# A change to a kernel

A Trainium2 kernel in Tile for eight cores. Each change is traced through the code before it is run; then its result is given, and at the end why.

## The inputs

From the reference program:

~~~python
kernel_name = 'mk_adaln_ffn_d1_seqx_r2_6b2e8a'
~~~

The reference program's inputs, by name, type and shape, before any split over the cores:

~~~text
x: bfloat16 [32, 128, 2048]
cond_128: bfloat16 [32, 128]
L0_cond_W0: bfloat16 [128, 128]
L0_cond_b0: bfloat16 [128]
L0_cond_W1: bfloat16 [128, 128]
L0_cond_b1: bfloat16 [128]
L0_cond_W2: bfloat16 [128, 8]
L0_cond_b2: bfloat16 [8]
L0_cond_weight: bfloat16 [8, 128, 128, 1]
L0_cond_bias_k: bfloat16 [8, 128]
L0_ffn_weight: bfloat16 [2048, 2048]
L0_ffn_bias: bfloat16 [2048]
L0_ffn_gate_w: bfloat16 [8, 2048]
L0_ffn_in_channel_scale: bfloat16 [8, 2048]
L0_ffn_out_channel_scale: bfloat16 [8, 2048]
~~~

## The kernel

This version passes the check below.

~~~python
import concourse.bass as bass
import concourse.tile as tile
from concourse import mybir
from concourse.masks import make_identity
from concourse.libnrt import PhysicalAddress
from concourse.kernels.custom_comms.operand import get_peer_info
from concourse.replica_groups import logical_to_physical_core_id
from contextlib import ExitStack
BF = mybir.dt.bfloat16
F32 = mybir.dt.float32
I8 = mybir.dt.int8
ACTF = mybir.ActivationFunctionType
ALU = mybir.AluOpType
AX = mybir.AxisListType
CORES = ("core_a", "core_b", "hbm")
def input_shard_spec():
    return {
        "x": (CORES, None, None),
        "cond_128": (CORES, None),
    }
def kernel(tc, ins, outs):
    nc = tc.nc
    out = outs[0].rearrange("b o h -> (b o) h")
    P = 128
    NB = 4
    H = 2048
    HC = H // P
    NJ = 4
    JW = 512
    SL = JW // 8
    E = 8
    NR = NJ * NB + 4
    NW = 8
    ND = 9
    G = 16
    HH = HC // 2
    x = ins["x"]
    W = ins["L0_ffn_weight"].rearrange("(j r q) h -> j r q h", j=NJ, r=8)
    ET = mybir.EngineType
    PE, POOL, ACT, DVE = ET.PE, ET.Pool, ET.Activation, ET.DVE
    with ExitStack() as ctx:
        const = ctx.enter_context(tc.tile_pool(name="const", bufs=1))
        work = ctx.enter_context(tc.tile_pool(name="work", bufs=2))
        ps_z = ctx.enter_context(tc.tile_pool(name="ps_z", bufs=2, space=bass.MemoryType.PSUM))
        ps_s = ctx.enter_context(tc.tile_pool(name="ps_s", bufs=2, space=bass.MemoryType.PSUM))
        ps_m = ctx.enter_context(tc.tile_pool(name="ps_m", bufs=4, space=bass.MemoryType.PSUM))
        recv = const.tile([P, NR - ND - NW, 7, JW], BF, name="recv")
        rx = nc.dram_tensor("rx_rounds", [7, ND, P, JW], BF)
        wt = const.tile([P, NJ, 2, 8, HH * SL], BF, name="wt")
        wi = const.tile([P, NJ, 2, 8, HH * SL], I8, name="wi")
        wts = const.tile([P, NJ, HC, SL], I8, name="wts")
        T1 = wi[:, 0].rearrange("p h r f -> p (h r f)").bitcast(BF).rearrange("p (r f) -> p r f", r=8)
        T2 = wi[:, 1].rearrange("p h r f -> p (h r f)").bitcast(BF).rearrange("p (r f) -> p r f", r=8)
        T4 = wi[:, 2].rearrange("p h r f -> p (h r f)").bitcast(BF).rearrange("p (r f) -> p r f", r=8)
        cc = ctx.enter_context(tc.collective(replica_groups=[list(range(8))], sems=2 * NJ + NR + 1,
                                             shared_outs=[recv[:], rx[:], wt[:], wi[:]]))
        sched = ExitStack()
        sched.enter_context(tc.manual_schedule(engines={PE, POOL, ACT, DVE}))
        def ctile(shape, dt, name):
            return const.tile(shape, dt, name=name)
        def column(v):
            return v.rearrange("(d o) -> d o", o=1)
        embT = ctile([P, NB], BF, "embT")
        W0 = ctile([P, P], BF, "W0")
        W1 = ctile([P, P], BF, "W1")
        W2 = ctile([P, E], BF, "W2")
        b01 = ctile([P, 2], BF, "b01")
        b0f = ctile([P, 1], F32, "b0f")
        b1f = ctile([P, 1], F32, "b1f")
        zero = ctile([P, 1], F32, "zero")
        warm = ctile([P, 2], F32, "warm")
        b2Pf = ctile([P, 1], F32, "b2Pf")
        b2 = ctile([P, E], BF, "b2")
        wkP = ctile([P, E, P], BF, "wkP")
        bkP = ctile([P, P], BF, "bkP")
        wn = ctile([P, H], BF, "wn")
        xs = [ctile([P, H], BF, f"x{b}") for b in range(NB)]
        fb = ctile([P, H], BF, "fb")
        sc = ctile([P, H], BF, "sc")
        oc = ctile([P, JW], BF, "oc")
        ident = ctile([P, P], BF, "ident")
        ones = ctile([P, P], BF, "ones")
        scr = xs[3]
        nc.vector.memset(scr[:, 0:JW], 0.0)
        nc.vector.memset(zero[:], 0.0)
        nc.vector.memset(ones[:], 1.0 / G)
        nc.vector.memset(bkP[:], 0.0)
        nc.vector.memset(sc[:], 0.0)
        us = [ctile([P, HC, P], BF, f"yT{b}") for b in range(NB)]
        wnb = [wn[:], us[NB - 1][:].rearrange("p c t -> p (c t)")]
        def load_w(j, eng, pid):
            k = j % 2
            eng.dma_start(out=wnb[j // 2][k * SL:(k + 1) * SL, :],
                          in_=W[j, bass.ds(pid, 1), :, :].rearrange("r q h -> (r q) h"))
        def load_fb(c0, c1):
            nc.gpsimd.dma_start(out=fb[:, c0:c1], in_=ins["L0_ffn_bias"][c0:c1].rearrange("(o k) -> o k", o=1)
                                .broadcast_to([P, c1 - c0]))
        half = H // 2
        nc.sync.dma_start(out=embT[:], in_=ins["cond_128"].rearrange("b d -> d b"),
                          allow_slow_non_contiguous=True)
        nc.scalar.dma_start(out=W0[:], in_=ins["L0_cond_W0"][:, :])
        nc.sync.dma_start(out=b01[:, 0:1], in_=column(ins["L0_cond_b0"]), allow_slow_non_contiguous=True)
        nc.scalar.dma_start(out=W1[:], in_=ins["L0_cond_W1"][:, :])
        nc.scalar.activation(warm[:, 0:1], zero[:], ACTF.Gelu)
        nc.sync.dma_start(out=b01[:, 1:2], in_=column(ins["L0_cond_b1"]), allow_slow_non_contiguous=True)
        nc.scalar.dma_start(out=xs[0][:, 0:half], in_=x[0, :, 0:half])
        pid_s = nc.sync.partition_id()
        load_w(0, nc.sync, pid_s)
        nc.scalar.dma_start(out=wkP[:], in_=ins["L0_cond_weight"].rearrange("k (g e) i u -> (k g) e (i u)", e=E))
        nc.sync.dma_start(out=xs[0][:, half:H], in_=x[0, :, half:H])
        nc.sync.dma_start(out=xs[1][:], in_=x[1])
        nc.gpsimd.dma_start(out=W2[:], in_=ins["L0_cond_W2"][:, :])
        nc.gpsimd.dma_start(out=b2[:], in_=ins["L0_cond_b2"].rearrange("(o k) -> o k", o=1).broadcast_to([P, E]))
        make_identity(nc, ident[:])
        nc.gpsimd.dma_start(out=bkP[:].rearrange("(k g) o -> k g o", g=G)[:, 0, :], in_=ins["L0_cond_bias_k"][:, :])
        nc.gpsimd.dma_start(out=sc[96:96 + E, :], in_=ins["L0_ffn_gate_w"][:, :])
        nc.gpsimd.dma_start(out=sc[0:E, :], in_=ins["L0_ffn_in_channel_scale"][:, :])
        nc.gpsimd.dma_start(out=sc[32:32 + E, :], in_=ins["L0_ffn_in_channel_scale"][:, :])
        for j in range(NJ):
            nc.gpsimd.dma_start(out=oc[32 * j:32 * j + E, :], in_=ins["L0_ffn_out_channel_scale"][:, j * JW:(j + 1) * JW])
        rpad, rT = [], []
        for i in range(2):
            rpad.append(ctile([P, 4, 32], BF, f"rpad{i}"))
            nc.gpsimd.memset(rpad[i][:], 0.0)
        for b in range(NB):
            rT.append(ctile([P, P], BF, f"rT{b}"))
        ob = [ctile([P, 2 * JW], BF, f"ob{t}") for t in range(NB)]
        Ss = [[ctile([P, HH, P], BF, f"S{i}{k}") for k in range(3)] for i in range(2)]
        pid_p = nc.gpsimd.partition_id()
        nc.vector.tensor_copy(b0f[:], b01[:, 0:1])
        nc.vector.tensor_copy(b1f[:], b01[:, 1:2])
        mask = ctile([P, G], BF, "mask")
        maskf = ctile([P, G], F32, "maskf")
        nc.vector.reduce_sum(maskf[:], ident[:].rearrange("p (k g) -> p g k", g=G), axis=AX.X)
        nc.vector.tensor_copy(mask[:], maskf[:])
        b2k = ctile([P, E], F32, "b2k")
        nc.vector.reduce_sum(b2k[:], ident[:].rearrange("p (k g) -> p k g", g=G), axis=AX.X)
        nc.vector.tensor_tensor(b2k[:], b2k[:], b2[:], ALU.mult)
        nc.vector.reduce_sum(b2Pf[:], b2k[:], axis=AX.X)
        W2r = ctile([P, E, G], BF, "W2r")
        nc.vector.tensor_copy(W2r[:], W2[:].unsqueeze(2).broadcast_to([P, E, G]))
        wps = ps_z.tile([P, JW], F32, name="wps", tag="z")
        def warm_pe(n, cols=JW):
            for _ in range(n):
                nc.tensor.matmul(wps[:, 0:cols], scr[:, 0:P], scr[:, 0:cols], start=True, stop=True)
        def mtile(name):
            return ps_m.tile([P, 512], F32, name=name, tag="m")
        def stile(name, shape, dt):
            return ps_s.tile(shape, dt, name=name, tag="s")
        warm_pe(5)
        h1p = mtile("h1p")
        nc.tensor.matmul(h1p[:, 0:NB], W0[:], embT[:], start=True, stop=True)
        h1 = ctile([P, NB], BF, "h1")
        nc.scalar.activation(h1[:], h1p[:, 0:NB], ACTF.Gelu, bias=b0f[:, 0:1])
        warm_pe(1)
        h2p = mtile("h2p")
        nc.tensor.matmul(h2p[:, 0:NB], W1[:], h1[:], start=True, stop=True)
        h2 = ctile([P, NB], BF, "h2")
        nc.scalar.activation(h2[:], h2p[:, 0:NB], ACTF.Gelu, bias=b1f[:, 0:1])
        nc.scalar.activation(warm[:, 1:2], zero[:], ACTF.Exp)
        warm_pe(2)
        attp = mtile("attp")
        lgTp = mtile("lgTp")
        for b in range(NB):
            nc.tensor.matmul(attp[:, b * E:(b + 1) * E], h2[:, b:b + 1].broadcast_to([P, P]), W2[:],
                             start=True, stop=True)
        nc.tensor.matmul(lgTp[:, 0:NB], W2r[:].rearrange("p k g -> p (k g)"), h2[:], start=True, stop=True)
        lg = ctile([P, NB, E], F32, "lg")
        nc.vector.tensor_tensor(lg[:], attp[:, 0:NB * E].rearrange("p (b k) -> p b k", k=E),
                                b2[:].unsqueeze(1).broadcast_to([P, NB, E]), ALU.add)
        mx = ctile([P, NB], F32, "mx")
        nc.vector.reduce_max(mx[:], lg[:], axis=AX.X)
        lgT = ctile([P, NB], F32, "lgT")
        nc.vector.scalar_tensor_tensor(lgT[:], lgTp[:, 0:NB], b2Pf[:, 0:1], mx[:], op0=ALU.add, op1=ALU.subtract)
        exT = ctile([P, NB], BF, "exT")
        nc.scalar.activation(exT[:], lgT[:], ACTF.Exp)
        sel = ctile([P, NB, G], BF, "sel")
        nc.vector.tensor_tensor(sel[:], mask[:].unsqueeze(1).broadcast_to([P, NB, G]),
                                exT[:].unsqueeze(2).broadcast_to([P, NB, G]), ALU.mult)
        def transpose_w(j):
            k = j % 2
            wp = stile("wp", [P, HC, SL], BF)
            for c in range(HC):
                nc.tensor.transpose(wp[:, c, :], wnb[j // 2][k * SL:(k + 1) * SL, c * P:(c + 1) * P],
                                    ident[k * SL:(k + 1) * SL, k * SL:(k + 1) * SL])
            for hh in range(2):
                cs = slice(hh * HH, (hh + 1) * HH)
                nc.scalar.activation(wts[:, j, cs, :], wp[:, cs, :], ACTF.Sign)
        def transpose_w23(h8):
            wp = stile("wp", [P, 8, P], BF)
            for c8 in range(8):
                c = 8 * h8 + c8
                nc.tensor.transpose(wp[:, c8, :], wnb[1][:, c * P:(c + 1) * P], ident[:])
            for j in (2, 3):
                nc.scalar.activation(wts[:, j, 8 * h8:8 * h8 + 8, :], wp[:, :, (j - 2) * SL:(j - 1) * SL], ACTF.Sign)
        def gather_w(j, hh):
            sem = cc.sems[2 * j + hh]
            cc.remote_dma_broadcast_einops(wi[:, j, hh], wts[:, j, hh * HH:(hh + 1) * HH, :].rearrange("p c q -> p (c q)"),
                                           remote_sem=sem, repeat="R p f -> S p R f")
            cc.wait_inc(sem, 16, acquire=[wi[:, j, hh]])
        def conv(eng, j, *quarters):
            for k in quarters:
                f = slice((k % 2) * (HH * SL // 2), (k % 2 + 1) * (HH * SL // 2))
                (nc.scalar.copy if eng is nc.scalar else eng.tensor_copy)(wt[:, j, k // 2, :, f], wi[:, j, k // 2, :, f])
        warm_pe(3)
        smp = mtile("smp")
        nc.tensor.matmul(smp[:, 0:NB], ones[:], exT[:], start=True, stop=True)
        rs = ctile([P, NB], F32, "rs")
        nc.vector.reciprocal(rs[:], smp[:, 0:NB])
        awp = ps_z.tile([P, E, NB * G], F32, name="awp", tag="z")
        for e in range(E):
            nc.tensor.matmul(awp[:, e, :], wkP[:, e, :], sel[:].rearrange("p b g -> p (b g)"), start=True, stop=True)
        aws = [ctile([P, P], BF, f"aw{b}") for b in range(NB)]
        def agg_evac(b):
            nc.vector.tensor_scalar(aws[b][:].rearrange("p (g e) -> p e g", e=E),
                                    awp[:].rearrange("p e (b g) -> p e b g", g=G)[:, :, b, :],
                                    rs[:, b:b + 1], None, op0=ALU.mult)
        att = ctile([P, NB], BF, "att")
        nc.vector.tensor_tensor(att[:], exT[:], rs[:], ALU.mult)
        agg_evac(0)
        abp = mtile("abp")
        for b in range(NB):
            nc.tensor.matmul(abp[:, b * P:(b + 1) * P], att[:, b:b + 1].broadcast_to([P, P]), bkP[:],
                             start=True, stop=True)
        ab = ctile([P, NB, P], F32, "ab")
        nc.vector.tensor_copy(ab[:].rearrange("p b t -> p (b t)"), abp[:])
        agg_evac(1)
        transpose_w(0)
        gather_w(0, 0)
        gather_w(0, 1)
        load_w(1, nc.gpsimd, pid_p)
        nc.gpsimd.dma_start(out=xs[2][:], in_=x[2])
        load_fb(0, JW)
        load_w(2, nc.gpsimd, pid_p)
        load_w(3, nc.gpsimd, pid_p)
        conv(nc.gpsimd, 0, 0, 2)
        def gate_t():
            gTp = stile("gTp", [P, HC * E], BF)
            for c in range(HC):
                nc.tensor.transpose(gTp[:, c * E:(c + 1) * E], sc[96:96 + E, c * P:(c + 1) * P],
                                    ident[96:96 + E, 96:96 + E])
            nc.vector.tensor_copy(gT[:].rearrange("p c e -> p (c e)"), gTp[:])
        gT = ctile([P, HC, E], BF, "gT")
        def y_part(b, biased_from=2, qs=(0, 2, 1, 3)):
            yT = us[b]
            for q in qs:
                yp = mtile("yp")
                biased = q >= biased_from
                if biased:
                    nc.tensor.matmul(yp[:], att[:, b:b + 1].broadcast_to([P, P]),
                                     bkP[:].unsqueeze(1).broadcast_to([P, 4, P]),
                                     start=True, stop=False, skip_group_check=True)
                for c4 in range(4):
                    c = q * 4 + c4
                    nc.tensor.matmul(yp[:, c4 * P:(c4 + 1) * P], xs[b][:, c * P:(c + 1) * P], aws[b][:],
                                     start=not biased, stop=True, skip_group_check=True)
                dst = yT[:, q * 4:(q + 1) * 4, :]
                src = yp[:].rearrange("p (c t) -> p c t", t=P)
                if biased:
                    nc.scalar.copy(dst, src)
                else:
                    nc.vector.tensor_tensor(dst, src, ab[:, b, :].unsqueeze(1).broadcast_to([P, 4, P]), ALU.add)
        def route_part(b, split=False):
            yT = us[b]
            lp = stile("lp", [P, E], F32)
            order = [q * 4 + c4 for q in (0, 2, 1, 3) for c4 in range(4)]
            for n, c in enumerate(order):
                nc.tensor.matmul(lp[:], yT[:, c, :], gT[:, c, :], start=(n == 0), stop=(n == HC - 1))
            nm = work.tile([P, 1], F32, name="nm")
            nc.vector.tensor_reduce(nm[:], lp[:], axis=AX.X, op=ALU.max, negate=True)
            re = work.tile([P, E], F32, name="re")
            rsum = work.tile([P, 1], F32, name="rsum")
            nc.scalar.activation(re[:], lp[:], ACTF.Exp, bias=nm[:, 0:1], accum_out=rsum[:, 0:1])
            rrec = work.tile([P, 1], F32, name="rrec")
            def recip():
                nc.vector.reciprocal(rrec[:], rsum[:])
            def scale():
                nc.vector.tensor_scalar(rpad[b % 2][:, :, 0:E], re[:].unsqueeze(1).broadcast_to([P, 4, E]),
                                        rrec[:, 0:1], None, op0=ALU.mult)
            if split:
                return recip, scale
            recip()
            scale()
        def r_part(b):
            rTp = stile("rTp", [P, P], BF)
            nc.tensor.transpose(rTp[:], rpad[b % 2][:].rearrange("p a b -> p (a b)"), ident[:])
            nc.vector.tensor_copy(rT[b][:], rTp[:])
        def s_mm(b):
            sp = [mtile("sp") for _ in range(4)]
            for hf in range(2):
                for c4 in range(4):
                    for g in range(2):
                        c = hf * 8 + g * 4 + c4
                        nc.tensor.matmul(sp[hf * 2 + g][:, c4 * P:(c4 + 1) * P],
                                         sc[32 * g:32 * g + E, c * P:(c + 1) * P], rT[b][32 * g:32 * g + E, :],
                                         start=True, stop=True)
            return sp
        def u_mul(b, sp, q):
            cs = slice(4 * q, 4 * q + 4)
            nc.vector.tensor_tensor(us[b][:, cs, :], us[b][:, cs, :], sp[q][:].rearrange("p (c t) -> p c t", t=P),
                                    ALU.mult)
        def s_part(b):
            sp = s_mm(b)
            for q in range(4):
                u_mul(b, sp, q)
        def o_part(t, p):
            ops = [stile("op", [P, JW], F32) for _ in range(2)]
            for k in range(2):
                j = 2 * p + k
                nc.tensor.matmul(ops[k][:], rT[t][32 * j:32 * j + E, :], oc[32 * j:32 * j + E, :], start=True, stop=True)
            for k in range(2):
                nc.scalar.copy(ob[t][:, k * JW:(k + 1) * JW], ops[k][:])
        def oscale(t, cols):
            c0 = cols.start % (2 * JW)
            return ob[t][:, c0:c0 + cols.stop - cols.start]
        zst = []
        pending = []
        def evac():
            if not pending:
                return
            t, cols, zp, added = pending.pop(0)
            w = cols.stop - cols.start
            zo = xs[t][:, cols]
            if not added:
                nc.vector.tensor_tensor(zo, zo, fb[:, cols], ALU.add)
            zm = work.tile([P, JW], BF, name="zm")
            nc.vector.tensor_tensor(zm[:, 0:w], zp[:, 0:w], oscale(t, cols), ALU.mult)
            nc.vector.tensor_tensor(zo, zm[:, 0:w], zo, ALU.add)
            zst.append((t, cols, zo))
        def main(j, t, hooks=(), added=False, at=1, r0=0, r1=8):
            hooks = dict(hooks)
            w = (r1 - r0) * SL
            cols = slice(j * JW + r0 * SL, j * JW + r1 * SL)
            zp = ps_z.tile([P, 512], F32, name="zp", tag="z")
            wv = wt[:, j].rearrange("p h r (c q) -> p h c r q", q=SL)
            for k in range(4):
                for c in range(4 * k, 4 * k + 4):
                    nc.tensor.matmul(zp[:, 0:w].rearrange("p (r q) -> p r q", q=SL), us[t][:, c, :],
                                     wv[:, c // HH, c % HH, r0:r1], start=(c == 0), stop=(c == HC - 1))
                if k == at:
                    evac()
                for f, a in hooks.get(k, ()):
                    f(*a)
            if added:
                nc.vector.tensor_tensor(xs[t][:, cols], xs[t][:, cols], fb[:, cols], ALU.add)
            pending.append((t, cols, zp, added))
        def B(j, hh):
            return wt[:, j, hh]
        def sum_s(pair):
            A1, A2 = us[2 * pair], us[2 * pair + 1]
            lo, hi = slice(0, HH), slice(HH, HC)
            S1, S2, S4 = (s[:] for s in Ss[pair])
            nc.vector.tensor_tensor(S1, A2[:, lo, :], A2[:, hi, :], ALU.add)
            nc.vector.tensor_tensor(S2, S1, A1[:, lo, :], ALU.subtract)
            nc.vector.tensor_tensor(S4, A1[:, hi, :], S2, ALU.subtract)
            nc.vector.tensor_tensor(A2[:, lo, :], A1[:, lo, :], A2[:, lo, :], ALU.subtract)
        def sum_t(p, which):
            jA, jB = 2 * p, 2 * p + 1
            o, a, b = {1: (T1, B(jB, 0), B(jA, 0)), 2: (T2, B(jB, 1), T1), 3: (B(jB, 0), B(jB, 1), B(jB, 0)),
                       4: (T4, B(jA, 1), T2)}[which]
            for h in range(2):
                r = slice(4 * h, 4 * h + 4)
                nc.vector.tensor_tensor(o[:, r], a[:, r], b[:, r], ALU.subtract)
        def add_bias(t, p):
            cols = slice(2 * p * JW, (2 * p + 2) * JW)
            nc.vector.tensor_tensor(xs[t][:, cols], xs[t][:, cols], fb[:, cols], ALU.add)
        def finish(t, cols, zin):
            w = cols.stop - cols.start
            zo = xs[t][:, cols]
            zm = work.tile([P, JW], BF, name="zm")
            nc.vector.tensor_tensor(zm[:, 0:w], zin, oscale(t, cols), ALU.mult)
            nc.vector.tensor_tensor(zo, zm[:, 0:w], zo, ALU.add)
            zst.append((t, cols, zo))
        def wino(pair, p, hooks=(), r0=0, r1=8):
            hooks = dict(hooks)
            ta, tb, jA, jB = 2 * pair, 2 * pair + 1, 2 * p, 2 * p + 1
            w = (r1 - r0) * SL
            colA = slice(jA * JW + r0 * SL, jA * JW + r1 * SL)
            colB = slice(jB * JW + r0 * SL, jB * JW + r1 * SL)
            S1, S2, S4 = (s[:] for s in Ss[pair])
            X, Y, Z = (mtile("zw") for _ in range(3))
            lo, hi = slice(0, HH), slice(HH, HC)
            P1 = work.tile([P, JW], F32, name="P1", bufs=1)
            U2 = work.tile([P, JW], F32, name="U2", bufs=1)
            U3 = work.tile([P, JW], F32, name="U3", bufs=1)
            ZF = work.tile([P, JW], F32, name="ZF", bufs=1)
            def add(o, i0, i1):
                nc.vector.tensor_tensor(o[:, 0:w], i0[:, 0:w], i1[:, 0:w], ALU.add)
            products = [(X, us[ta][:, lo], B(jA, 0)), (Y, S2, T2), (Z, S1, T1), (Y, us[tb][:, lo], B(jB, 0)),
                        (X, us[ta][:, hi], B(jA, 1)), (Z, S4, B(jB, 1)), (Y, us[tb][:, hi], T4)]
            for n, (acc, a, bm) in enumerate(products):
                bv = bm.rearrange("p r (c q) -> p c r q", q=SL)
                for c in range(HH):
                    nc.tensor.matmul(acc[:, 0:w].rearrange("p (r q) -> p r q", q=SL), a[:, c, :], bv[:, c, r0:r1],
                                     start=(n < 3 and c == 0), stop=(c == HH - 1), skip_group_check=True)
                if n == 0:
                    nc.scalar.copy(P1[:, 0:w], X[:, 0:w])
                elif n == 1:
                    add(U2, Y, P1)
                elif n == 3:
                    add(U3, Y, P1)
                    add(ZF, Z, U3)
                    finish(tb, colB, ZF[:, 0:w])
                elif n == 4:
                    finish(ta, colA, X[:, 0:w])
                elif n == 5:
                    add(ZF, Z, U2)
                    finish(ta, colB, ZF[:, 0:w])
                elif n == 6:
                    add(ZF, Y, P1)
                    finish(tb, colA, ZF[:, 0:w])
                for f, args in hooks.get(n, ()):
                    f(*args)
        gate_t()
        y_part(0)
        agg_evac(2)
        agg_evac(3)
        route_part(0)
        y_part(1, 0, (0, 1))
        r_part(0)
        s_part(0)
        conv(nc.scalar, 0, 1, 3)
        main(0, 0, {0: [(y_part, (1, 4, (2,)))], 1: [(y_part, (1, 4, (3,))), (transpose_w, (1,))],
                    2: [(route_part, (1,))], 3: [(y_part, (2, 2, (0, 2))), (r_part, (1,))]})
        gather_w(1, 0)
        gather_w(1, 1)
        nc.gpsimd.dma_start(out=xs[3][:], in_=x[3])
        load_fb(JW, H)
        y_part(2, 2, (1, 3))
        s_part(1)
        transpose_w23(0)
        gather_w(2, 0)
        gather_w(3, 0)
        conv(nc.gpsimd, 1, 0, 1)
        conv(nc.vector, 1, 2, 3)
        main(0, 1, {0: [(route_part, (2,))], 1: [(o_part, (0, 0)), (transpose_w23, (1,))], 2: [(r_part, (2,))]}, at=2)
        gather_w(2, 1)
        gather_w(3, 1)
        conv(nc.gpsimd, 2, 0, 1)
        s_part(2)
        o_part(1, 0)
        sum_t(0, 1)
        y_part(3, 4, (0, 1))
        main(1, 0, {0: [(y_part, (3, 2, (2, 3)))], 1: [(route_part, (3,)), (sum_t, (0, 2))], 2: [(r_part, (3,))]}, at=1)
        s_part(3)
        o_part(2, 0)
        conv(nc.scalar, 2, 2, 3)
        main(1, 1, {0: [(sum_s, (1,)), (o_part, (3, 0))], 1: [(conv, (nc.scalar, 3, 0, 1, 2, 3)), (sum_t, (0, 4))],
                    2: [(add_bias, (2, 0)), (add_bias, (3, 0))]}, at=0)
        def part2():
            sum_s(0)
            o_part(0, 1)
            o_part(1, 1)
        wino(1, 0, {0: [(evac, ()), (sum_t, (0, 3))], 2: [(sum_t, (1, 1))], 4: [(sum_t, (1, 2)), (part2, ())],
                    5: [(sum_t, (1, 3))], 6: [(sum_t, (1, 4))]})
        wino(0, 1, {0: [(add_bias, (0, 1)), (add_bias, (1, 1))], 4: [(o_part, (2, 1)), (o_part, (3, 1))],
                    5: [(add_bias, (2, 1)), (add_bias, (3, 1))]})
        wino(1, 1, r0=0, r1=4)
        wino(1, 1, r0=4, r1=8)
        sched.close()
        for arm in tc.SwitchCoreId([mybir.EngineType.Pool, mybir.EngineType.SP], n=128):
            me = arm.logical % 8
            base = arm.logical - me
            free = cc.sems[2 * NJ + NR]
            at = lambda r: PhysicalAddress.from_phys(
                logical_to_physical_core_id(base + r, arm.node_id_4), node_id=arm.node_id_4)
            old = wt[:, 0:2].rearrange("p j h r f -> p (j h r f)")
            start, w0 = NR - NW, 7 * JW // 2
            def land(r, w):
                if r < ND:
                    return rx[:, r, :, 0:w]
                if r < start:
                    return recv[:, r - ND, :, 0:w].rearrange("p s f -> s p f")
                k = (r - start) * w0
                return old[:, k:k + 7 * w].rearrange("p (s f) -> s p f", s=7)
            if me != 0:
                peer = get_peer_info(arm.pa, at(0))
                for r, (t, cols, zo) in enumerate(zst):
                    if r == start:
                        back = get_peer_info(at(0), arm.pa).peer_dma_mask.bit_count()
                        cc.wait_inc(free, back, block_collective=True)
                    cc.remote_dma(land(r, cols.stop - cols.start)[me - 1], zo, remote_sem=cc.sems[2 * NJ + r],
                                  pid=peer.peer_pid, routing_id=peer.peer_routing_id,
                                  dma_engine_mask=peer.peer_dma_mask)
            else:
                cc.wait_entry_barrier(synchronizes=[recv[:], rx[:]])
                for s in range(1, 8):
                    peer = get_peer_info(arm.pa, at(s))
                    cc.remote_sem_update(free, pid=peer.peer_pid, routing_id=peer.peer_routing_id,
                                         dma_engine_mask=peer.peer_dma_mask, release=[wt[:, 0:2]])
                arm_order = ExitStack()
                arm_order.enter_context(tc.manual_schedule(engines={ET.SP}))
                tot = sum(get_peer_info(at(s), arm.pa).peer_dma_mask.bit_count() for s in range(1, 8))
                for r, (t, cols, zo) in enumerate(zst):
                    nc.sync.dma_start(out=out[t * P:(t + 1) * P, cols], in_=zo)
                    o4 = out.rearrange("(s t p) h -> s t p h", s=8, p=P)[1:8, t, :, cols]
                    src = land(r, cols.stop - cols.start)
                    cc.wait_inc(cc.sems[2 * NJ + r], tot, acquire=[src])
                    if r < ND:
                        nc.sync.dma_start(out=o4, in_=src)
                    else:
                        nc.sync.dma_start(out=o4.rearrange("s p h -> p s h"), in_=src.rearrange("s p h -> p s h"))
                arm_order.close()
~~~

## The check

Each version is built for the chip and then run in the instruction-level simulator with its race detector on. The run must end, and the outputs must be finite and agree with the reference within bounds. A version can fail by a data race, a semaphore race, a deadlock, NaN or inf, wrong values, a read of memory that it has not written, or a refusal by the build. The simulator fills memory that was never written with NaN and refuses most reads of bytes that still belong to an earlier tile. Tile gives a tile its slot at its first write; tiles of one tag take their slots in the order in which the code first writes them, while other ready work may be reordered; a deadlock over slots is found when the kernel is built.

## Change 1, to the kernel above

~~~diff
--- before.py
+++ after.py
@@ -417,43 +417,38 @@
         agg_evac(3)
         route_part(0)
         y_part(1, 0, (0, 1))
+        warm_pe(1)
         r_part(0)
         s_part(0)
+        warm_pe(3)
         conv(nc.scalar, 0, 1, 3)
         main(0, 0, {0: [(y_part, (1, 4, (2,)))], 1: [(y_part, (1, 4, (3,))), (transpose_w, (1,))],
-                    2: [(route_part, (1,))], 3: [(y_part, (2, 2, (0, 2))), (r_part, (1,))]})
+                    2: [(route_part, (1,)), (y_part, (2, 2, (0, 2))), (r_part, (1,)), (y_part, (2, 2, (1, 3))),
+                        (s_part, (1,)), (o_part, (0, 0))]})
         gather_w(1, 0)
         gather_w(1, 1)
         nc.gpsimd.dma_start(out=xs[3][:], in_=x[3])
         load_fb(JW, H)
-        y_part(2, 2, (1, 3))
-        s_part(1)
         transpose_w23(0)
         gather_w(2, 0)
         gather_w(3, 0)
         conv(nc.gpsimd, 1, 0, 1)
-        conv(nc.vector, 1, 2, 3)
-        main(0, 1, {0: [(route_part, (2,))], 1: [(o_part, (0, 0)), (transpose_w23, (1,))], 2: [(r_part, (2,))]}, at=2)
+        main(0, 1, {0: [(route_part, (2,))], 1: [(transpose_w23, (1,)), (r_part, (2,))], 2: [(s_part, (2,)), (o_part, (1, 0))]}, at=0)
         gather_w(2, 1)
         gather_w(3, 1)
+        conv(nc.vector, 1, 2, 3)
         conv(nc.gpsimd, 2, 0, 1)
-        s_part(2)
-        o_part(1, 0)
-        sum_t(0, 1)
-        y_part(3, 4, (0, 1))
-        main(1, 0, {0: [(y_part, (3, 2, (2, 3)))], 1: [(route_part, (3,)), (sum_t, (0, 2))], 2: [(r_part, (3,))]}, at=1)
-        s_part(3)
-        o_part(2, 0)
+        main(0, 2, {0: [(y_part, (3, 4, (0, 1)))], 1: [(y_part, (3, 2, (2, 3)))], 3: [(route_part, (3,))]})
+        main(1, 0, {0: [(r_part, (3,))], 1: [(s_part, (3,)), (o_part, (2, 0))]})
         conv(nc.scalar, 2, 2, 3)
-        main(1, 1, {0: [(sum_s, (1,)), (o_part, (3, 0))], 1: [(conv, (nc.scalar, 3, 0, 1, 2, 3)), (sum_t, (0, 4))],
-                    2: [(add_bias, (2, 0)), (add_bias, (3, 0))]}, at=0)
-        def part2():
-            sum_s(0)
-            o_part(0, 1)
-            o_part(1, 1)
-        wino(1, 0, {0: [(evac, ()), (sum_t, (0, 3))], 2: [(sum_t, (1, 1))], 4: [(sum_t, (1, 2)), (part2, ())],
-                    5: [(sum_t, (1, 3))], 6: [(sum_t, (1, 4))]})
-        wino(0, 1, {0: [(add_bias, (0, 1)), (add_bias, (1, 1))], 4: [(o_part, (2, 1)), (o_part, (3, 1))],
+        main(1, 1, {0: [(o_part, (3, 0))]})
+        main(0, 3)
+        conv(nc.scalar, 3, 0, 1, 2, 3)
+        main(1, 2, {0: [(sum_s, (0,))]})
+        main(1, 3, {0: [(sum_t, (1, 1)), (add_bias, (0, 1)), (add_bias, (1, 1))], 2: [(o_part, (0, 1)), (o_part, (1, 1))]})
+        evac()
+        sum_t(1, 2)
+        wino(0, 1, {0: [(sum_t, (1, 3))], 1: [(sum_t, (1, 4))], 4: [(o_part, (2, 1)), (o_part, (3, 1)), (sum_s, (1,))],
                     5: [(add_bias, (2, 1)), (add_bias, (3, 1))]})
         wino(1, 1, r0=0, r1=4)
         wino(1, 1, r0=4, r1=8)
~~~

### Trace

1. The diff, hunk by hunk.
 - `warm_pe(1)` before `r_part(0)` and `warm_pe(3)` after `s_part(0)`: PE writes to `wps` (ps_z, tag "z"), reading `scr` = `xs[3]`.
 - `main(0, 0)` hook 2 now holds route_part(1), y_part(2), r_part(1), s_part(1), o_part(0,0): tags m and s, `us`, `rT`, `ob[0]`.
 - `conv(nc.vector, 1, 2, 3)` moves below `main(0, 1)`, which takes at=0 and hooks transpose_w23(1), r_part(2), s_part(2), o_part(1,0).
 - `main(0, 2)` is new, with y_part(3) and route_part(3). `main(1, 0)` holds r_part(3), s_part(3), o_part(2,0).
 - `main(0, 3)`, `main(1, 2)` and `main(1, 3)` replace `wino(1, 0)`; sum_t(0, ·) is gone.
 - sum_s(0) goes to `main(1, 2)`, sum_s(1) to `wino(0, 1)` hook 4, and the sum_t(1, ·) calls are spread over `main(1, 3)` through `wino(0, 1)`.

2. Does the number of rounds still match NR = 4·4 + 4 = 20? Eight mains give 8 entries in `zst`, provided each is evacuated. `wino(0, 1)` gives 4, and two `wino(1, 1)` halves give 4 each. The total is 20. Rounds 12 to 19 have width 256, matching `w0 = 7 * JW // 2`, and rounds 9 to 11 fill the 3 slots of `recv`. The semaphore count and landing shapes agree.

3. Can the late `warm_pe` calls block the tag "z"? `wps` and `awp` occupy the two slots. `wps` now lives until `warm_pe(3)`, which is earlier in PE order than the first `zp`. `awp` ends at `agg_evac(3)`, earlier still. `zp` of `main(0, 0)` therefore finds a slot. The read of `scr` uses columns 0:512, set by the memset; `nc.gpsimd.dma_start(out=xs[3][:], in_=x[3])` comes later in the code, so Tile orders it after the reads. This closes.

4. Does `zp` get a third live tile? Each main evacuates its predecessor before the next main begins. In trips: main(0,0) pops nothing and appends (t0, j0); main(0,1) pops it; main(0,2) pops (t1, j0); main(1,0) pops (t2, j0). The last, main(1,3), pops (t2, j3 excluded) in truth (t2, j1), and the bare `evac()` pops (t3, j1). Two slots suffice, on condition that the list is right; step 5 sets out the order in full.

5. Correction to the wording of step 4: the signature is `main(j, t)`, so the appended pairs (j, t) are (0,0), (0,1), (0,2), (1,0), (1,1), (0,3), (1,2), (1,3), and each is popped in the main after it. main(1,3) pops (1,2), and the bare evac pops (1,3). Depth never exceeds 2.

6. Who writes `ob[t]` before each pop reads it? `evac` multiplies by `oscale(t, cols)`, that is `ob[t][:, c0:...]` with c0 = `cols.start % 1024`. The writer is `nc.scalar.copy(ob[t][:, k * JW:(k + 1) * JW], ops[k][:])` in `o_part`.
 - Pop of (0,0) in main(0,1) at k=0: o_part(0,0) was emitted in main(0,0) hook 2. Written.
 - Pop of (0,1) in main(0,2) at k=1: o_part(1,0) was emitted in main(0,1) hook 2. Written.
 - Pop of (0,2) in main(1,0): the call is `main(1, 0, {0: [(r_part, (3,))], 1: [(s_part, (3,)), (o_part, (2, 0))]})`, with default `at=1`. The body reads `if k == at: evac()` and only then `for f, a in hooks.get(k, ()): f(*a)`. At k=1 the evacuation is emitted first: `zp * ob[2][:, 0:512]`. s_part(3) and o_part(2,0) follow.

7. Could an earlier call have filled `ob[2]`? The o_part calls before that point are (0,0) and (1,0). `ob = [ctile([P, 2 * JW], BF, f"ob{t}") ...]` gives each t its own tile, with no memset and no DMA into it. Could scheduling put the ACT copy ahead of the DVE read? Dependencies are traced in emission order, so the copy that comes after the read is a write after read and waits for the read. DVE and ACT are also under `manual_schedule`. The read of `ob[2][:, 0:512]` comes before any write of that tile, on every core and every schedule. This one stands.

8. Other pops: (1,0) in main(1,1) reads `ob[0][:, 512:1024]`, written. (0,3) in main(1,2) needs o_part(3,0), emitted in main(1,1) hook 0. (1,2) in main(1,3) comes after o_part(2,0). o_part(0,1) and (1,1) at main(1,3) hook 2 overwrite `ob[0]` and `ob[1]` after their last j=0,1 readers. Only (0,2) is early.

9. `us` and weights: sum_s(0) in main(1,2) alters `us[1]` after its last plain use in main(1,1). sum_s(1) at `wino(0, 1)` n=4 follows main(1,3). sum_t(1,3) overwrites `B(3, 0)` after sum_t(1,1) read it, and product n=3 comes after that. T1, T2 and T4 lie over `wi[:, 0]`, `wi[:, 1]` and `wi[:, 2]`, whose convs are all emitted earlier. conv of j=3 precedes sum_t(1,1). `us[3]`, shared with `wnb[1]`, is rewritten by y_part(3) only after transpose_w23(1). These hold.

10. Moved conv and PSUM: `conv(nc.vector, 1, 2, 3)` still precedes main(1,0), the first reader of `wt[:, 1]`. s_mm takes all four tag m slots, and every earlier `yp` has its reader emitted before it. `wino` takes three. PSUM operands go to DVE, ACT and PE only, as the Trainium skill requires in its page on PSUM, which bars GpSimd. No cycle appears.

11. Weighing: the only fault is certain and early, the multiply in main(1,0) that reads `ob[2]` before its first write. The simulator holds NaN in unwritten memory, and the tile has no slot before its first write, so a read-of-unwritten report is the likeliest form; NaN in the product or a refusal while building are the lesser alternatives. The forecast is a failure by a read of memory never written.

Verdict before the run: it reads memory that it has not written, or goes out of bounds (chance of passing: 4 in 100).

### Result

The version read memory that it had not written, or went out of bounds.

~~~text
concourse.bass_interp.WorkerFailure: Worker process crashed during simulation: 2 (exit code 1), 4 (exit code 1), 5 (exit code 1), 6 (exit code 1), 7 (exit code 1)
Worker 2 raised RuntimeError: Attempt to read data for sbuf tensor ob2_187 (id: 45) accessed memory that's uninitialized
(The other workers' errors are in this exception's `raised`, and on stderr.)
~~~

## Trying a fix

Steps 6 and 7 found it: "sbuf tensor ob2_187" is `ob[2]`, which `main(1, 0)` reads at its default `at=1` before `o_part(2, 0)` fills it. Five workers crashed; only worker 2's message is printed. The repair moves that evacuation to trip 2, keeping every hook.

~~~diff
--- before.py
+++ after.py
@@ -440,5 +440,5 @@
         conv(nc.gpsimd, 2, 0, 1)
         main(0, 2, {0: [(y_part, (3, 4, (0, 1)))], 1: [(y_part, (3, 2, (2, 3)))], 3: [(route_part, (3,))]})
-        main(1, 0, {0: [(r_part, (3,))], 1: [(s_part, (3,)), (o_part, (2, 0))]})
+        main(1, 0, {0: [(r_part, (3,))], 1: [(s_part, (3,)), (o_part, (2, 0))]}, at=2)
         conv(nc.scalar, 2, 2, 3)
         main(1, 1, {0: [(o_part, (3, 0))]})
~~~

At k=1 `o_part(2, 0)` emits the copies into `ob[2]`; at k=2 `evac` reads them. Its old `zp` lives one trip longer, but `main(1, 1)` asks for the next z slot only afterwards, so two slots suffice. Every other pop follows its `o_part`, the biases are added once each, and the rounds stay 20 with the last eight 256 wide. The remaining risk is a second fault in the new order of `sum_s`, `sum_t` and conversions. Chance of passing: 90 in 100.

The patched version passed the check.

The pass confirms that the pop of (0, 2) was the only fault the check met; the patched version was not run on a chip. The patch gives up the evacuation at k=1. Another place to mend, which was not tried, is hook 0 of `main(1, 0)`, where `o_part(2, 0)` could stand, since `rT[2]` is filled in `main(0, 1)`.

## Why change 1 failed

The deciding rule comes from the code and from the way Tile tracks dependencies: they follow the traced order, and in `main` the line `if k == at: evac()` stands before the hooks of the same k.

Before the change there was no `main(0, 2)`. `o_part(2, 0)` was a plain call after `main(1, 0, ...)`, and its output was first read in `wino(1, 0, ...)`.

A chip would be harmed too (not run): leftover SBUF bytes would scale columns 0:512 of token tile 2.

The trace in hindsight. The forecast was right, and steps 6 and 7 decided it.

The pops that step 4 lists are right. Only its phrase "(t2, j3 excluded)" for `main(1, 3)` is muddled, and the same sentence corrects it to (t2, j1), which is (1, 2) in the (j, t) order of step 5.

Step 11's "the tile has no slot before its first write" was offered only as support. The run reported an allocated tensor as uninitialized, the form that the step called likeliest, and the build did not refuse the version.

The patched version passes with the rest of the change intact, which agrees with what steps 2, 3, 8, 9 and 10 found about rounds, slots, pops, weights and moved conversions, as far as the simulator goes.

To carry over. When a schedule change moves a producer into a hook of a loop that also issues the consumer, check the order inside one iteration, here `evac()` before the hooks at equal k, for every read of what the producer writes. A read placed before the tile's first write finds memory never written, or bytes that still belong to an earlier tile; one placed before a later write finds the tile's earlier contents.
